# A change to a kernel

A Trainium2 kernel in raw Bass. Each change is traced through the code before it is run; then its result is given, and at the end why.

## The inputs

From the reference program:

~~~python
kernel_name = 'mk_xattn_ffn_d1_seqx_r4_1ac5d1'
~~~

The reference program's inputs, by name, type and shape:

~~~text
x: float32 [8, 256, 512]
ctx_2048: float32 [8, 256, 512]
_lenS2: int32 [8]
L0_xattn_w_q: float32 [512, 512]
L0_xattn_b_q: float32 [512]
L0_xattn_w_k: float32 [512, 512]
L0_xattn_b_k: float32 [512]
L0_xattn_w_v: float32 [512, 512]
L0_xattn_b_v: float32 [512]
L0_xattn_w_k_img: float32 [512, 512]
L0_xattn_b_k_img: float32 [512]
L0_xattn_w_v_img: float32 [512, 512]
L0_xattn_b_v_img: float32 [512]
L0_xattn_w_o: float32 [512, 512]
L0_xattn_b_o: float32 [512]
L0_xattn_g_q: float32 [512]
L0_xattn_g_k: float32 [512]
L0_xattn_g_k_img: float32 [512]
L0_ffn_router_weight: float32 [8, 512]
L0_ffn_router_bias: float32 [8]
L0_ffn_gate_up_proj: float32 [8, 512, 1024]
L0_ffn_gate_up_proj_bias: float32 [8, 1024]
L0_ffn_down_proj: float32 [8, 512, 512]
L0_ffn_down_proj_bias: float32 [8, 512]
~~~

## The kernel

This version passes the check below. Parts that the changes do not touch are left out, as marked.

~~~python
from contextlib import ExitStack
import numpy as np
import concourse.bass as bass
from concourse import mybir
F32 = mybir.dt.float32
F32R = mybir.dt.float32r
BF16 = mybir.dt.bfloat16
U32 = mybir.dt.uint32
I32 = mybir.dt.int32
ALU = mybir.AluOpType
ACT = mybir.ActivationFunctionType
AX = mybir.AxisListType.X
B = 8
S = 256
D = 512
NH = 16
# ... lines 17 to 20 left out
LN_EPS = 1e-5
# ... lines 22 to 24 left out
LIMIT = 7.0
NT = 23
ER = 2048
RW = 520
SKIP = 4096
TR = NE * ER // 128
GW = 2048
DW = 2056
def program(nc, x, ctxT, wqkvo, bias, bd3, rwT, wga, wgb, wd, cst, cm, out):
# ... lines 34 to 38 left out
    with ExitStack() as top:
# ... lines 40 to 48 left out
        def pe(fn, *waits):
            return op("tensor", fn, *waits)
        def dve(fn, *waits):
            return op("vector", fn, *waits)
        def act(fn, *waits):
            return op("scalar", fn, *waits)
        def pool(fn, *waits):
            return op("gpsimd", fn, *waits)
        def dma(eng, key, fn, *waits):
            if key not in dsem:
                dsem[key] = top.enter_context(nc.semaphore(f"d_{key}"))
# ... lines 60 to 63 left out
        def load(key, dst, src, *waits, eng="sync"):
            return dma(eng, key, lambda e: e.dma_start(dst, src), *waits)
        def sb(ctx, name, shape, dt=F32):
            return ctx.enter_context(nc.sbuf_tensor(name, shape, dt))
        bank = [top.enter_context(nc.psum_tensor(f"bank{i}", [128, 512], F32)) for i in range(8)]
        free = [[] for _ in range(8)]
        ident = sb(top, "ident", [128, 128])
# ... lines 71 to 75 left out
        half = sb(top, "half", [128, 2])
# ... lines 77 to 81 left out
        t_rw = load("rw", rw[:], rwT)
# ... lines 83 to 102 left out
        def mm3(o, lh, ll, rh, rl):
            def emit(e):
                n = len(lh)
                last = None
                for c in range(n):
                    for j, (a, b) in enumerate(((lh[c], rh[c]), (lh[c], rl[c]), (ll[c], rh[c]))):
                        last = nc.tensor.matmul(o, a, b, start=(c == 0 and j == 0), stop=(c == n - 1 and j == 2))
                return last
            return emit
        def transposes(o, src, n, np_=128, w=128):
            def emit(e):
                for k in range(n):
                    last = nc.tensor.transpose(o[:, k * np_:(k + 1) * np_], src[:, k * w:(k + 1) * w],
# ... lines 116 to 118 left out
        def split_psum(hi, lo, src, ready, *waits):
            th = act(lambda e: e.activation(hi, src, ACT.Copy), ready, *waits)
            tl = dve(lambda e: e.tensor_tensor(lo, src, hi.bitcast(F32), ALU.subtract), th)
# ... lines 122 to 131 left out
        with ExitStack() as ctx:
            WH = [sb(ctx, f"wh{i}", [128, C * D], F32R) for i in range(3)] + [whi3]
# ... lines 134 to 163 left out
            def load_batch(b):
                p = b % 2
                x_in[b] = load(f"x{p}", xt[p][:], x[b * S:(b + 1) * S, :].rearrange("(t p) d -> p t d", p=128), x_free[p])
                c_in[b] = load(f"c{p}", cr[p][:], ctxT[b], *c_free[p])
# ... lines 168 to 170 left out
            def load_w(i, p, *waits):
                return load(f"w{p}", wraw[p][:], wqkvo[i], *waits)
            def split_w(i, p, ready):
                th = act(lambda e: e.activation(WH[i][:], wraw[p][:], ACT.Copy), ready)
                tl = dve(lambda e: e.tensor_tensor(WL[i][:], wraw[p][:], WH[i][:].bitcast(F32), ALU.subtract), th)
# ... lines 176 to 193 left out
            def layer_norm(b):
                p = b % 2
                for t in range(2):
                    s_ = dve(lambda e, t=t: e.bn_stats(st6[:, t, :], xt[p][:, t, :]), x_in[b], ln_free[0])
                for t in range(2):
                    a_ = dve(lambda e, t=t: e.bn_aggr(mv[:, t, :], st6[:, t, :]), s_)
                v_ = dve(lambda e: e.tensor_scalar(ve[:], mv[:, :, 1], LN_EPS, None, ALU.add), a_)
                r_ = pool(lambda e: e.tensor_tensor(rs[:], ve[:], half[:], ALU.pow), v_, t_half)
                for t in range(2):
                    n_ = dve(lambda e, t=t: e.tensor_scalar(hn[t][:], xt[p][:, t, :], mv[:, t, 0:1], rs[:, t:t + 1],
                                                            ALU.subtract, ALU.mult), r_, hn_free[t])
                    ln_t[(b, t)] = n_
                ln_free[0] = n_
                x_free[p] = n_
            ln_free = [None]
            ln_t = {}
            def ln_transposes(b):
                p = b % 2
                for t in range(2):
# ... lines 213 to 216 left out
                    th, tl = split_psum(hth[p][:, :, t * 128:(t + 1) * 128], htl[p][:, :, t * 128:(t + 1) * 128],
# ... lines 218 to 220 left out
            def ctx_split(b):
                p = b % 2
                th = act(lambda e: e.activation(cth[p][:], cr[p][:], ACT.Copy), c_in[b], ct_free[p])
                tl = dve(lambda e: e.tensor_tensor(ctl[p][:], cr[p][:], cth[p][:].bitcast(F32), ALU.subtract), th)
# ... lines 225 to 235 left out
            def bd_split():
                th = act(lambda e: e.activation(bdh[:], bdr[:], ACT.Copy), t_bd)
                tl = dve(lambda e: e.tensor_tensor(bdl[:], bdr[:], bdh[:].bitcast(F32), ALU.subtract), th)
                tm = dve(lambda e: e.tensor_scalar(bdl[:], bdl[:], ML, None, ALU.mult), tl, t_cm)
                return dve(lambda e: e.scalar_tensor_tensor(out=bds[:], in0=bdh[:].bitcast(F32), scalar=MH, in1=bdl[:],
                                                            op0=ALU.mult, op1=ALU.add), tm)
# ... lines 242 to 245 left out
            def project(b, kind, t):
# ... lines 247 to 259 left out
                g = pe(mm3(bank[k][:], lh, ll, rh, rl), *ready, *w_t[kind], *free[k])
                if kind == 2:
                    a = dve(lambda e: e.tensor_tensor(vt[p][:, t * D:(t + 1) * D], bank[k][:], bi[2][:], ALU.add),
                            g, b_in, vt_free[p])
                    free[k] = [a]
# ... lines 265 to 267 left out
                a = dve(lambda e: e.tensor_tensor(pf[u][:], bank[k][:], bi[kind][:], ALU.add), g, b_in, pf_free[u])
                free[k] = [a]
                s_ = act(lambda e: e.activation(sqj[:], pf[u][:], ACT.Square, accum_out=ss[u][:]), a)
                m_ = dve(lambda e: e.tensor_scalar(ss[u][:], ss[u][:], 1.0 / D, RMS_EPS, ALU.mult, ALU.add), s_)
                r_ = pool(lambda e: e.tensor_tensor(sr[u][:], ss[u][:], half[:, 0:1], ALU.pow), m_, t_half)
                return g, (u, r_)
            def normalise(kind, u, r_):
                return dve(lambda e: e.scalar_tensor_tensor(out=pf[u][:], in0=pf[u][:], scalar=sr[u][:, 0:1],
                                                            in1=bi[3 + kind][:], op0=ALU.mult, op1=ALU.mult), r_)
            def to_heads(b, kind, t, u, n_):
                k = tbank()
                g = pe(transposes(bank[k], pf[u], 4), n_, *free[k])
                pf_free[u] = g
                src = bank[k][:].rearrange("p (c n) -> p c n", c=4)
                th, tl = split_psum(qth[kind][:, :, t * 128:(t + 1) * 128], qtl[kind][:, :, t * 128:(t + 1) * 128],
                                    src, g, qt_free[kind])
                free[k] = [th, tl]
                return th, tl
            def store_heads(b, kind, th, tl):
                dst = (qs if kind == 0 else ks)[b]
                for n, (tile, tok) in enumerate(((qth[kind], th), (qtl[kind], tl))):
                    for h4 in range(4):
                        o = dst[n].rearrange("d (h m) -> d h m", h=4)[:, h4, :]
                        i = tile[32 * h4:32 * h4 + 32, :, :].bitcast(F32).rearrange("p c n -> p (c n)")
                        z = load(f"s{kind}", o, i, tok)
                qt_free[kind] = z
# ... lines 294 to 304 stand in the diff
                gq, q1 = project(b, 0, 1)
                ht_free[p] = gq
# ... lines 307 to 309 left out
                if b + 1 < B:
                    ln_transposes(b + 1)
                gv, vv = project(b, 2, 1)
                ct_free[p] = gv
                vt_free[p] = v_out[b] = load(f"v{p}", vs[b], vt[p][:], vv)
                nk1 = normalise(1, *k1)
                store_heads(b, 0, *to_heads(b, 0, 1, q1[0], nq1))
# ... lines 317 to 324 stand in the diff
            over_a = [(done[n], count[n]) for n in ("tensor", "vector", "scalar", "gpsimd")] + \
                     [(dsem[k], dcount[k]) for k in ("s0", "s1", "v0", "v1")]
        with ExitStack() as ctx:
            qst = [sb(ctx, f"qst{i}", [128, NH, S], F32R) for i in range(3)]
# ... lines 329 to 335 stand in the diff
            oh_ = [sb(ctx, f"oh{i}", [128, C, S], F32R) for i in range(2)]
            ol_ = [sb(ctx, f"ol{i}", [128, C, S], F32R) for i in range(1)]
            xb = [sb(ctx, f"xb{i}", [128, D]) for i in range(2)]
            hr = [sb(ctx, f"hr{i}", [128, RW]) for i in range(2)]
            h2t = sb(ctx, "h2t", [128, 512])
            st6B = sb(ctx, "st6b", [128, 6])
# ... lines 342 to 347 stand in the diff
            ixf = sb(ctx, "ixf", [128, 2, 8])
            oht = sb(ctx, "oht", [128, 2, 2, NE])
# ... lines 350 to 355 left out
            M = sb(ctx, "M", [128, 2, NE], BF16)
# ... lines 357 to 363 left out
            st_in = {}
            st_free = [over_a, over_a, over_a]
            v_in = {}
            one_t = []
            for i in range(3):
                one_t.append(dve(lambda e, i=i: e.memset(kst[i][96:97, :, :].bitcast(F32), 1.0), *(over_a if i == 0 else ())))
            def load_stacks(b):
                i = b % 3
                w = list(st_free[i])
                for n, (dst, src, tok, part) in enumerate(((qst, qs, q_out, (0, 0, 1)), (kst, ks, k_out, (0, 1, 0)))):
                    for quad, plane in enumerate(part):
                        st_in[b] = load(f"st{i}", dst[i][32 * quad:32 * quad + 32, :, :].bitcast(F32)
                                        .rearrange("p h n -> p (h n)"), src[b][plane], tok[b], *w)
                v_in[b] = load(f"vb{i}", vb[i][:], vs[b], v_out[b], *w)
            mx_t = {}
            nm_t = {}
            m_in = {}
            mx_free = [over_a, over_a]
            def head(b, cb, h4):
                return h4 * 4 + cb
            def score_max(b, n):
                cb, h4 = divmod(n, 4)
                s_ = head(b, cb, h4)
                i = b % 3
                k = n % 2
                def emit(e):
                    for t in range(2):
                        last = nc.tensor.matmul(bank[k][:, t * 256:(t + 1) * 256],
                                                qst[i][0:96, s_, t * 128:(t + 1) * 128], kst[i][0:96, s_, :],
# ... lines 393 to 419 stand in the diff
            def probs(b, n):
                cb, h4 = divmod(n, 4)
                s_ = head(b, cb, h4)
                i = b % 3
                k = 2 + n % 2
                u = pn[0] % 6
                pn[0] += 1
                def emit(e):
                    for t in range(2):
                        last = nc.tensor.matmul(bank[k][:, t * 256:(t + 1) * 256],
# ... lines 430 to 436 stand in the diff
                return g
            o_t = {}
# ... lines 439 to 441 left out
            def values(b, g4):
                k = 4 + gn[0] % 2
                f = gn[0] % 2
                gn[0] += 1
                us = [pt_t[(b, 4 * g4 + j)] for j in range(4)]
                def emit(e):
                    for half_ in range(2):
                        for t in range(2):
                            for j in range(4):
                                lhs = onef[:] if half_ else vb[b % 3][:, t * D + g4 * 128 + 32 * j:t * D + g4 * 128 + 32 * j + 32]
                                last = nc.tensor.matmul(bank[k][32 * j:32 * j + 32, half_ * 256:half_ * 256 + 256], lhs,
                                                        pt[us[j][0]][:, t * 256:(t + 1) * 256],
                                                        start=(t == 0), stop=(t == 1))
                    return last
                g = pe(emit, *[u[1] for u in us], v_in[b], t_onef, *free[k])
                for u in us:
                    pt_free[u[0]] = g
                r_ = dve(lambda e: e.reciprocal(rec[0][:], bank[k][:, 256:512]), g)
                m_ = dve(lambda e: e.tensor_tensor(of[f][:], bank[k][:, 0:256], rec[0][:], ALU.mult), r_, of_free[f])
                free[k] = [m_]
                h_ = act(lambda e: e.activation(oh_[b % 2][:, g4, :], of[f][:], ACT.Copy), m_, o_free[b % 2])
                l_ = pool(lambda e: e.tensor_tensor(ol_[0][:, g4, :], of[f][:], oh_[b % 2][:, g4, :].bitcast(F32),
                                                    ALU.subtract), h_, o_free[(b + 1) % 2])
                of_free[f] = l_
                o_t[b] = (h_, l_)
                return g
            xb_free = [None, None]
            xb_in = {}
            hr_free = [None, None]
# ... lines 471 to 475 left out
            def load_x(b):
                for t in range(2):
# ... lines 478 to 484 stand in the diff
                rl = [wlo3[:, c * D:(c + 1) * D] for c in range(C)]
                g = pe(mm3(bank[k][:], lh, ll, rh, rl), *o_t[b], *w_t[3], *free[k])
                if t == 1:
                    o_free[b % 2] = g
                p_ = pool(lambda e: e.tensor_tensor(xb[t][:], xb[t][:], bo[:], ALU.add), xb_in[(b, t)], b_in)
                a_ = dve(lambda e: e.tensor_tensor(xb[t][:], bank[k][:], xb[t][:], ALU.add), g, p_)
                free[k] = [a_]
# ... lines 492 to 524 stand in the diff
                for t in range(2):
                    m_ = dve(lambda e, t=t: e.max(m8[:, t, :], lg[:, t, :]), c_)
                d_ = dve(lambda e: e.tensor_tensor(dd[:], m8[:, :, 1], m8[:, :, 0], ALU.subtract), m_)
                e_ = act(lambda e: e.activation(ee[:], dd[:], ACT.Exp), d_)
                for t in range(2):
                    i_ = dve(lambda e, t=t: e.max_index(ix[:, t, :], m8[:, t, :], lg[:, t, :]), m_)
                f_ = dve(lambda e: e.tensor_copy(ixf[:], ix[:]), i_)
                o_ = dve(lambda e: e.tensor_tensor(oht[:], IOTA, ixf[:, :, 0:2].unsqueeze(3).to_broadcast([128, 2, 2, NE]),
                                                   ALU.is_equal), f_)
                M_ = dve(lambda e: e.tensor_tensor(M[:], oht[:, :, 0, :], oht[:, :, 1, :], ALU.add), o_, rk[0])
                s_ = dve(lambda e: e.tensor_scalar(se[:], ee[:], 1.0, None, ALU.add), e_)
                w_ = dve(lambda e: e.reciprocal(wa[:], se[:]), s_)
                w2_ = dve(lambda e: e.tensor_tensor(wb[:], ee[:], wa[:], ALU.mult), w_)
                for t in range(2):
                    a_ = dve(lambda e, t=t: e.tensor_scalar(tmp8[:, t, :], oht[:, t, 0, :], wa[:, t:t + 1], None, ALU.mult), w_)
                for t in range(2):
                    y_ = dve(lambda e, t=t: e.scalar_tensor_tensor(out=hr[t][:, 512:520], in0=oht[:, t, 1, :],
                                                                   scalar=wb[:, t:t + 1], in1=tmp8[:, t, :],
                                                                   op0=ALU.mult, op1=ALU.add), a_, w2_, *([hr_free[t]]))
                for t in range(2):
                    z_ = dve(lambda e, t=t: e.tensor_copy(sc3[:, t, 0, :].bitcast(F32R), hr[t][:, 512:520]), y_, s3_free[0])
                for t in range(2):
                    z1 = dve(lambda e, t=t: e.tensor_copy(sc3[:, t, 1, :], sc3[:, t, 0, :]), z_)
                    z2 = dve(lambda e, t=t: e.tensor_tensor(sc3[:, t, 2, :], hr[t][:, 512:520], sc3[:, t, 0, :], ALU.subtract), z_)
                return M_, y_, z2
# ... lines 550 to 556 stand in the diff
                    nc.tensor.matmul(r[:, 8:16], tri[:], M[:, 1, :], start=True, stop=False)
                    nc.tensor.matmul(r[:, 8:16], ones[:], M[:, 0, :], start=False, stop=True)
                    nc.tensor.matmul(r[:, 16:24], ones[:], M[:, 0, :], start=True, stop=False)
                    return nc.tensor.matmul(r[:, 16:24], ones[:], M[:, 1, :], start=False, stop=True)
                g = pe(emit, M_, t_tri, t_ones, *free[k])
                rk[0] = g
                p_ = dve(lambda e: e.tensor_tensor(pos[:], bank[k][:, 0:16].rearrange("p (t e) -> p t e", t=2),
                                                   run[:].unsqueeze(1).to_broadcast([128, 2, NE]), ALU.add), g, t_run, run_t[0])
                n_ = dve(lambda e: e.tensor_tensor(run[:], bank[k][:, 16:24], run[:], ALU.add), p_)
                run_t[0] = n_
                free[k] = [n_]
                q_ = dve(lambda e: e.tensor_tensor(pr[:], oht[:], pos[:].unsqueeze(2).to_broadcast([128, 2, 2, NE]), ALU.mult), p_)
                r_ = dve(lambda e: e.tensor_reduce(sl[:], pr[:].rearrange("p t j e -> p (t j) e"), AX, ALU.add), q_)
                i_ = dve(lambda e: e.tensor_copy(si[b % 2][:], sl[:]), r_, si_free[b % 2])
                for t in range(2):
                    for j in range(2):
                        n = 2 * t + j
                        z = dma("gpsimd", f"sc{b % 2}", lambda e, n=n, t=t: e.indirect_dma_start(
                            slot, bass.IndirectOffsetOnAxis(ap=si[b % 2][:, n:n + 1], axis=0),
                            TOK[:, 2 * b + t:2 * b + t + 1], None), i_, t_slot)
                    hr_free[t] = load(f"hr{t}", hb[b * S + t * 128:b * S + (t + 1) * 128, :], hr[t][:], y_)
# ... lines 578 to 584 stand in the diff
                                                   sc3[:, t, :, :].rearrange("p a e -> p (a e)"), ident[:])
                    return last
                g = pe(emit, z2, *free[k])
                s3_free[0] = g
# ... lines 589 to 595 stand in the diff
                    free[k] = [d_]
                    xb_free[t] = d_
                    ob_free[t] = load(f"ob{t}", out[b * S + t * 128:b * S + (t + 1) * 128, :], ob[t][:], d_)
                s3t_free[0] = g
                base_out.append(ob_free[0])
                base_out.append(ob_free[1])
# ... lines 602 to 639 stand in the diff
        with ExitStack() as ctx:
            raw = [sb(ctx, f"raw{i}", [128, DW]) for i in range(3)]
            wh = [sb(ctx, f"eh{i}", [128, 3, GW], F32R) for i in range(2)]
            wl = [sb(ctx, f"el{i}", [128, 3, GW], F32R) for i in range(2)]
            gb = [sb(ctx, f"gb{i}", [128, 8]) for i in range(2)]
# ... lines 645 to 647 left out
            ga = [sb(ctx, f"ga{i}", [128, S]) for i in range(2)]
            up = [sb(ctx, f"up{i}", [128, S]) for i in range(2)]
# ... lines 650 to 658 left out
            tab = sb(ctx, "tab", [2 * NT, 128])
            ids = sb(ctx, "ids", [128, 2 * NT])
            ti = sb(ctx, "ti", [128, 2 * NT], U32)
# ... lines 662 to 667 left out
            b8 = sb(ctx, "b8", [128, NT, NE])
            Ei = sb(ctx, "Ei", [128, NT])
            ohE = sb(ctx, "ohE", [128, NT, NE])
            e0 = sb(ctx, "e0", [128, 1])
            pd = sb(ctx, "pd", [128, NT])
            gx = sb(ctx, "gx", [128, 2 * NT], U32)
            wx = sb(ctx, "wx", [128, NT], U32)
            ba = sb(ctx, "ba", [128, NT])
            def bc(ap, n):
                return ap.unsqueeze(2).to_broadcast([128, NT, n])
            def ch(fn, *w):
                last[0] = dve(fn, last[0], *w)
                return last[0]
            last = [run_t[0]]
            ch(lambda e: e.tensor_tensor(cn[:], run[:], EBASE, ALU.subtract), *over_b)
            ch(lambda e: e.tensor_scalar(ci[:], cn[:], 255.0, None, ALU.add))
            ch(lambda e: e.tensor_scalar(cj[:], ci[:], 8, None, ALU.logical_shift_right))
            ch(lambda e: e.tensor_copy(nt[:], cj[:]))
            ch(lambda e: e.tensor_tensor_scan(en[:], onef[:, 0:NE], nt[:], 0.0, ALU.mult, ALU.add), t_onef)
            ch(lambda e: e.tensor_tensor(sn[:], en[:], nt[:], ALU.subtract))
            ch(lambda e: e.tensor_tensor(b8[:], TI8, en[:].unsqueeze(1).to_broadcast([128, NT, NE]), ALU.is_ge))
            ch(lambda e: e.tensor_reduce(Ei[:], b8[:], AX, ALU.add))
            ch(lambda e: e.tensor_tensor(ohE[:], IT8, bc(Ei[:], NE), ALU.is_equal))
            ch(lambda e: e.tensor_scalar(gj[:], en[:], SPT, None, ALU.is_le))
            ch(lambda e: e.tensor_reduce(gk[:, 0:1], gj[:], AX, ALU.add))
            ch(lambda e: e.tensor_scalar(gj[:], IO8, gk[:, 0:1], None, ALU.is_equal))
            ch(lambda e: e.tensor_tensor(gj[:], gj[:], sn[:], ALU.mult))
            ch(lambda e: e.tensor_reduce(gk[:, 1:2], gj[:], AX, ALU.add))
            ch(lambda e: e.tensor_scalar(gk[:, 2:3], gk[:, 0:1], float(ER // 128), SPR, ALU.mult, ALU.add))
            ch(lambda e: e.scalar_tensor_tensor(out=gk[:, 3:4], in0=gk[:, 1:2], scalar=-2.0, in1=gk[:, 2:3],
                                                op0=ALU.mult, op1=ALU.add))
            ch(lambda e: e.tensor_scalar(gk[:, 2:3], gk[:, 3:4], float(TR), None, ALU.min))
            t_gi = ch(lambda e: e.tensor_copy(gi[:], gk[:, 2:3]))
            t_tab = dma("gpsimd", "tab", lambda e: e.indirect_dma_start(
                tab[:], None, slot.rearrange("(a n) o -> a (n o)", n=128),
                bass.IndirectOffsetOnAxis(ap=gi[0:2 * NT, :], axis=0)), t_gi, *over_b)
            ch(lambda e: e.tensor_scalar(e0[:], Ei[:, 0:1], -float(NE), None, ALU.add))
            ch(lambda e: e.tensor_scalar(pd[:], Ei[:], float(NE), e0[:, 0:1], ALU.is_equal, ALU.mult))
            ch(lambda e: e.tensor_tensor(Ei[:], Ei[:], pd[:], ALU.add))
            ch(lambda e: e.tensor_tensor(ohE[:], IT8, bc(Ei[:], NE), ALU.is_equal))
            ch(lambda e: e.tensor_scalar(ba[:], Ei[:], 128.0, PIDX, ALU.mult, ALU.add))
            t_wx = ch(lambda e: e.tensor_copy(wx[:], ba[:]))
            g_ids = pe(lambda e: nc.tensor.transpose(bank[0][:, 0:2 * NT], tab[:], ident[0:2 * NT, 0:2 * NT]), t_tab, *free[0])
            ch(lambda e: e.tensor_copy(ids[:], bank[0][:, 0:2 * NT]), g_ids)
            free[0] = [last[0]]
            t_ti = ch(lambda e: e.tensor_copy(ti[:], ids[:]))
# ... lines 714 to 720 stand in the diff
            w_ok = {}
            rn = [0]
# ... lines 723 to 730 left out
            def fetch_w(i, part):
                src = (wga, wgb, wd)[part]
                n = GW if part < 2 else DW
                z = gather(f"raw{part}", raw[part][:, 0:n], src, wx[:, i:i + 1], t_wx, *(raw_free[part] or ()),
                           *(over_b if i == 0 else ()))
                w_in[(i, part)] = z
            w_in = {}
# ... lines 738 to 749 stand in the diff
            x_ok = {}
            xh_free = [None, None]
            ww_free = [None, None]
            ww_t = {}
            def turn_x(i):
                p = i % 2
                for r in range(2):
                    k = 4 + r
                    g = pe(transposes(bank[k], xs[p][:, r, :], 4), xs_in[i], *free[k])
                    th, tl = split_psum(xh[p][:, :, r * 128:(r + 1) * 128], xl[p][:, :, r * 128:(r + 1) * 128],
                                        bank[k][:].rearrange("p (c n) -> p c n", c=4), g, xh_free[p])
                    free[k] = [th, tl]
                a_ = dve(lambda e: e.tensor_tensor(pw[:], xs[p][:, :, 512:520],
                                                   ohE[:, i, :].unsqueeze(1).to_broadcast([128, 2, NE]), ALU.mult), xs_in[i])
                ww_t[i] = dve(lambda e: e.tensor_reduce(ww[p][:], pw[:], AX, ALU.add), a_, ww_free[p])
                xs_free[p] = [g, a_]
                x_ok[i] = (th, tl)
# ... lines 767 to 769 left out
            up_free = [None, None]
            sg_free = [None, None]
            mn = [0]
            def gate_up(i, m):
# ... lines 774 to 778 left out
                def emit(e):
                    for h in range(2):
                        o = bank[k][:, h * 256:(h + 1) * 256]
                        for c in range(C):
                            off = (c % 2) * 1024 + h * 512 + m * 128
                            lh = wh[p][:, c // 2, off:off + 128]
# ... lines 785 to 787 left out
                            last_ = nc.tensor.matmul(o, ll, xh[p][:, c, :], start=False, stop=(c == C - 1))
                    return last_
# ... lines 790 to 805 stand in the diff
                ga_free[q] = z_
                up_free[q] = z_
                sg_free[q] = l_
                a_ok[i] = (h_, l_)
            ys_free = [None, None]
            add_t = [None]
            def down(i, r):
                p = i % 2
                k = 6 + r
                lh = [ah[p][:, c, r * 128:(r + 1) * 128] for c in range(C)]
                ll = [al[p][:, c, r * 128:(r + 1) * 128] for c in range(C)]
                rh = [wh[p][:, 2, c * D:(c + 1) * D] for c in range(C)]
                rl = [wl[p][:, 2, c * D:(c + 1) * D] for c in range(C)]
                g = pe(mm3(bank[k][:], lh, ll, rh, rl), *a_ok[i], *w_ok[(i, 2)], *free[k])
# ... lines 820 to 826 stand in the diff
            def add_rows(i, toks):
                p = i % 2
                prev = add_t[0]
                for r in range(2):
                    z = dma("gpsimd", f"add{p}", lambda e, r=r: e.indirect_dma_start(
                        out, bass.IndirectOffsetOnAxis(ap=ti[:, 2 * i + r:2 * i + r + 1], axis=0), ys[r][:], None,
                        bounds_check=T - 1, oob_is_err=False, compute_op=ALU.add), toks[r], t_ti, *(prev or base_out))
                for r in range(2):
                    ys_free[r] = z
                add_t[0] = [z]
            fetch_x(0)
            for part in range(3):
                fetch_w(0, part)
            fetch_x(1)
            for part in range(3):
                split_expert(0, part)
            turn_x(0)
            for part in range(3):
                fetch_w(1, part)
# ... lines 846 to 860 stand in the diff
                            fetch_x(i + 2)
                        split_expert(i + 1, 1)
                        if i + 2 < NT:
                            fetch_w(i + 2, 1)
                    gate_up(i, 2)
                    if i + 1 < NT:
                        split_expert(i + 1, 2)
                        if i + 2 < NT:
# ... lines 869 to 872 left out
        def drive(name):
            def body(e):
                seen = {}
                for fn, waits, sem, n in queues[name]:
                    for s, v in waits:
                        if seen.get(id(s), 0) < v:
# ... lines 879 to 888 left out
def constants():
# ... lines 890 to 901 left out
    i = np.arange(NT)
    cm[:, 136:136 + 8 * NT] = np.repeat(i, 8)
    cm[:, 320:320 + 8 * NT] = np.tile(np.arange(8), NT)
# ... lines 905 to 940 left out
~~~

## The check

Each version is built for the chip and then run in the instruction-level simulator with its race detector on. The run must end, and the outputs must be finite and agree with the reference within bounds. A version can fail by a data race, a semaphore race, a deadlock, NaN or inf, wrong values, a read of memory that it has not written, or a refusal by the build. The simulator fills memory that was never written with NaN and refuses most reads of bytes that still belong to an earlier tile. The race detector takes semaphore waits and drains, with what follows from them, as order. Queue order serves between TensorE's matmuls and transposes, except in the row-tile case below; on another engine it does not order a compute instruction's write after an earlier compute instruction's read, whatever the distance. It also counts as data races, when nothing orders them, two engines on one PSUM bank and 32-partition quadrant, reads included; two matmuls from different row tiles of one tiling mode into one bank and quadrant; and two Pool instructions in which different Q7 cores both read or both write the same 16 partitions, the cores being counted from each operand's start partition. A wait on an engine's compute instruction covers its earlier compute instructions. Most reads of SBUF or PSUM bytes last written under another tensor's name are refused, padding included.

## Change 1, to the kernel above

~~~diff
--- before.py
+++ after.py
@@ -294,11 +294,13 @@
                 (q_out if kind == 0 else k_out)[b] = z
             for b in range(B):
                 p = b % 2
-                if b + 1 < B:
-                    layer_norm(b + 1)
+                if 0 < b and b + 1 < B:
+                    load_batch(b + 1)
                 _, q0 = project(b, 0, 0)
                 _, k0 = project(b, 1, 0)
                 nq0 = normalise(0, *q0)
+                if b + 1 < B:
+                    layer_norm(b + 1)
                 _, _ = project(b, 2, 0)
                 nk0 = normalise(1, *k0)
                 to_heads(b, 0, 0, q0[0], nq0)
@@ -317,8 +319,6 @@
                 if b + 1 < B:
                     ctx_split(b + 1)
                 store_heads(b, 1, *to_heads(b, 1, 1, k1[0], nk1))
-                if b + 2 < B:
-                    load_batch(b + 2)
                 if b == 0:
                     later[0]()
                     t_bds = bd_split()
@@ -329,7 +329,7 @@
             kst = [sb(ctx, f"kst{i}", [128, NH, S], F32R) for i in range(3)]
             vb = [sb(ctx, f"vb{i}", [128, 2 * D]) for i in range(3)]
             mx = [sb(ctx, f"mx{i}", [128, 2, NH]) for i in range(2)]
-            nm = [sb(ctx, f"nm{i}", [NH, 2, 128]) for i in range(2)]
+            nm = [sb(ctx, f"nm{i}", [8, 2, 128]) for i in range(2)]
             pt = [sb(ctx, f"pt{i}", [128, 512]) for i in range(6)]
             rec = [sb(ctx, f"rec{i}", [128, S]) for i in range(1)]
             of = [sb(ctx, f"of{i}", [128, S]) for i in range(2)]
@@ -342,6 +342,8 @@
             mvB = sb(ctx, "mvb", [128, 2])
             veB = sb(ctx, "veb", [128, 1])
             rsB = sb(ctx, "rsb", [128, 1])
+            nmB = sb(ctx, "nmb", [128, 1])
+            nm_free = [None]
             lg = sb(ctx, "lg", [128, 2, NE])
             m8 = sb(ctx, "m8", [128, 2, 8])
             ix = sb(ctx, "ix", [128, 2, 8], U32)
@@ -393,27 +395,27 @@
                                                 start=True, stop=True)
                     return last
                 g = pe(emit, st_in[b], *free[k])
-                d_ = dve(lambda e: e.tensor_reduce(mx[b % 2][:, :, s_], bank[k][:].rearrange("p (t n) -> p t n", t=2),
+                d_ = dve(lambda e: e.tensor_reduce(mx[b % 2][:, :, n], bank[k][:].rearrange("p (t n) -> p t n", t=2),
                                                    AX, ALU.max), g, *mx_free[b % 2])
                 free[k] = [d_]
-                mx_t[b] = d_
-            def send_max(b):
-                k = ubank()
+                mx_t[(b, n // 8)] = d_
+            def send_max(b, half_):
+                k = 7
                 def emit(e):
                     for t in range(2):
-                        last = nc.tensor.transpose(bank[k][0:NH, t * 128:(t + 1) * 128], mx[b % 2][:, t, :], ident[:])
+                        last = nc.tensor.transpose(bank[k][0:8, t * 128:(t + 1) * 128],
+                                                   mx[b % 2][:, t, 8 * half_:8 * half_ + 8], ident[:])
                     return last
-                g = pe(emit, mx_t[b], *free[k])
-                mx_free[b % 2] = [g]
-                a_ = act(lambda e: e.activation(nm[b % 2][:].rearrange("h t n -> h (t n)"), bank[k][0:NH, 0:256],
-                                                ACT.Copy, scale=-1.0), g, m_in.get(b - 2))
+                g = pe(emit, mx_t[(b, half_)], *free[k])
+                if half_:
+                    mx_free[b % 2] = [g]
+                a_ = act(lambda e: e.activation(nm[half_][:].rearrange("h t n -> h (t n)"), bank[k][0:8, 0:256],
+                                                ACT.Copy, scale=-1.0), g, m_in.get((b - 1, half_)))
                 free[k] = [a_]
-                m_in[b] = load(f"m{b % 2}", qst[b % 3][96:97, :, :].bitcast(F32),
-                               nm[b % 2][:].rearrange("h t n -> h (t n)"), a_)
-            ub = [0]
-            def ubank():
-                ub[0] += 1
-                return 6 + (ub[0] - 1) % 2
+                row = qst[b % 3][96:97, :, :].bitcast(F32).rearrange("p (h c) n -> p c h n", c=4)
+                for j in range(2):
+                    m_in[(b, half_)] = load(f"m{half_}", row[:, 2 * half_ + j, :, :],
+                                            nm[half_][4 * j:4 * j + 4, :, :].rearrange("h t n -> h (t n)"), a_)
             pt_free = [None] * 6
             pt_t = {}
             pn = [0]
@@ -430,7 +432,7 @@
                                                 kst[i][0:97, s_, t * 128:(t + 1) * 128], qst[i][0:97, s_, :],
                                                 start=True, stop=True)
                     return last
-                g = pe(emit, st_in[b], m_in[b], one_t[2], *free[k])
+                g = pe(emit, st_in[b], m_in[(b, n // 8)], one_t[2], *free[k])
                 a_ = act(lambda e: e.activation(pt[u][:], bank[k][:], ACT.Exp, scale=SCALE), g, pt_free[u])
                 free[k] = [a_]
                 pt_t[(b, n)] = (u, a_)
@@ -478,7 +480,7 @@
                     xb_in[(b, t)] = load(f"xb{t}", xb[t][:], x[b * S + t * 128:b * S + (t + 1) * 128, :], xb_free[t],
                                          *(over_a if b == 0 else ()))
             def out_project(b, t):
-                k = ubank()
+                k = 6 + t
                 lh = [oh_[b % 2][:, c, t * 128:(t + 1) * 128] for c in range(C)]
                 ll = [ol_[0][:, c, t * 128:(t + 1) * 128] for c in range(C)]
                 rh = [whi3[:, c * D:(c + 1) * D] for c in range(C)]
@@ -492,33 +494,37 @@
                 s_ = dve(lambda e: e.bn_stats(st6B[:], xb[t][:]), a_)
                 s_ = dve(lambda e: e.bn_aggr(mvB[:], st6B[:]), s_)
                 v_ = dve(lambda e: e.tensor_scalar(veB[:], mvB[:, 1:2], LN_EPS, None, ALU.add), s_)
-                r_ = pool(lambda e: e.tensor_tensor(rsB[:], veB[:], half[:, 0:1], ALU.pow), v_)
-                h_ = dve(lambda e: e.tensor_scalar(hr[t][:, 0:512], xb[t][:], mvB[:, 0:1], rsB[:, 0:1],
-                                                   ALU.subtract, ALU.mult), r_, hr_free[t])
+                r_ = pool(lambda e: e.tensor_tensor(rsB[:], veB[:], half[:, 0:1], ALU.pow), v_, nm_free[0])
+                n_ = dve(lambda e: e.tensor_scalar(nmB[:], mvB[:, 0:1], rsB[:, 0:1], -1.0, ALU.mult, ALU.mult), r_, nm_free[0])
+                h_ = act(lambda e: e.activation(hr[t][:, 0:512], xb[t][:], ACT.Identity, scale=rsB[:, 0:1],
+                                                bias=nmB[:, 0:1]), n_, hr_free[t])
+                nm_free[0] = h_
                 x2_t[(b, t)] = a_
                 h2_t[(b, t)] = h_
             h2t_free = [None]
-            def router(b, t):
-                k = ubank()
+            def router_turn(b, t):
+                k = 7
                 g = pe(transposes(bank[k], hr[t], 4), h2_t[(b, t)], *free[k])
                 a_ = act(lambda e: e.activation(h2t[:], bank[k][:], ACT.Copy), g, h2t_free[0])
                 free[k] = [a_]
-                k2 = lgb[0]
+                h2t_t[0] = a_
+            h2t_t = [None]
+            def router(b, t):
+                k = 6
                 def emit(e):
                     for c in range(C):
-                        last = nc.tensor.matmul(bank[k2][:, t * 8:t * 8 + 8], h2t[:, c * 128:(c + 1) * 128],
+                        last = nc.tensor.matmul(bank[k][:, t * 8:t * 8 + 8], h2t[:, c * 128:(c + 1) * 128],
                                                 rw[:, c * NE:(c + 1) * NE], start=(c == 0), stop=(c == C - 1))
                     return last
-                g = pe(emit, a_, t_rw, *free[k2])
+                g = pe(emit, h2t_t[0], t_rw, *free[k])
                 h2t_free[0] = g
-                free[k2] = [g]
+                free[k] = [g]
                 lg_t[(b, t)] = g
-            lgb = [0]
             rk = [None]
             si_free = [None, None]
             pass
             def choose(b):
-                k2 = lgb[0]
+                k2 = 6
                 c_ = dve(lambda e: e.tensor_tensor(lg[:].rearrange("p t e -> p (t e)"), bank[k2][:, 0:16], RB, ALU.add),
                          lg_t[(b, 0)], lg_t[(b, 1)])
                 free[k2] = [c_]
@@ -550,7 +556,7 @@
             s3_free = [None]
             s3t_free = [None]
             def rank(b, M_, y_, z2):
-                k = ubank()
+                k = 7
                 def emit(e):
                     r = bank[k]
                     nc.tensor.matmul(r[:, 0:8], tri[:], M[:, 0, :], start=True, stop=True)
@@ -578,7 +584,7 @@
                 si_free[b % 2] = z
             run_t = [None]
             def add_bias(b, z2):
-                k = ubank()
+                k = 6
                 def emit(e):
                     for t in range(2):
                         last = nc.tensor.transpose(bank[k][0:24, t * 128:(t + 1) * 128],
@@ -589,7 +595,7 @@
                 a_ = act(lambda e: e.activation(s3t[:], bank[k][0:24, 0:256], ACT.Copy), g, s3t_free[0])
                 free[k] = [a_]
                 for t in range(2):
-                    k = ubank()
+                    k = 7 - t
                     g = pe(lambda e, t=t, k=k: nc.tensor.matmul(bank[k][:], s3t[:, t * 128:(t + 1) * 128], bds[:],
                                                                 start=True, stop=True), a_, t_bds, *free[k])
                     d_ = dve(lambda e, t=t, k=k: e.tensor_tensor(ob[t][:], bank[k][:], xb[t][:], ALU.add), g, ob_free[t])
@@ -602,38 +608,44 @@
             load_stacks(0)
             load_x(0)
             load_stacks(1)
-            hold = {}
+            load_stacks(2)
             for step in range(-1, B + 1):
                 bB, bC, bD = step + 1, step, step - 1
                 for n in range(NH):
                     if bB < B:
                         score_max(bB, n)
+                        if n == 9:
+                            send_max(bB, 0)
                     if 0 <= bC < B:
-                        gp = probs(bC, n)
+                        probs(bC, n)
+                        if n == 1:
+                            send_max(bC, 1)
                         if n >= 5 and n % 4 == 1:
                             values(bC, n // 4 - 1)
-                    if 0 <= bD < B:
-                        if n == 2:
+                    if 0 <= bD:
+                        if n == 1:
+                            gv = values(bD, 3)
+                            if bD + 3 < B:
+                                st_free[bD % 3] = [gv]
+                                load_stacks(bD + 3)
+                        elif n == 4:
                             out_project(bD, 0)
-                        if n == 3:
+                        elif n == 5:
                             out_project(bD, 1)
-                if 0 <= bC < B:
-                    gv = values(bC, 3)
-                    st_free[bC % 3] = [gv]
-                if bB < B:
-                    send_max(bB)
-                if 0 <= bD < B:
-                    router(bD, 0)
-                    router(bD, 1)
-                    M_, y_, z2 = choose(bD)
-                    rank(bD, M_, y_, z2)
-                    add_bias(bD, z2)
-                    if bD + 1 < B:
-                        load_x(bD + 1)
-                if bC >= 0 and bC + 3 < B:
-                    load_stacks(bC + 3)
-                if step == -1:
-                    load_stacks(2)
+                        elif n == 7:
+                            router_turn(bD, 0)
+                        elif n == 8:
+                            router(bD, 0)
+                            router_turn(bD, 1)
+                        elif n == 10:
+                            router(bD, 1)
+                            M_, y_, z2 = choose(bD)
+                        elif n == 12:
+                            rank(bD, M_, y_, z2)
+                        elif n == 14:
+                            add_bias(bD, z2)
+                            if bD + 1 < B:
+                                load_x(bD + 1)
             over_b = [(done[n], count[n]) for n in ("tensor", "vector", "scalar", "gpsimd")] + base_out[-2:] + \
                      [(dsem[k], dcount[k]) for k in ("sc0", "sc1", "hr0", "hr1")]
         wo_ctx.close()
@@ -714,7 +726,7 @@
             ch(lambda e: e.tensor_scalar(ids[:], ids[:], float(T - 1), None, ALU.min))
             t_gx = ch(lambda e: e.tensor_copy(gx[:], ids[:]))
             raw_free = [None] * 3
-            wh_free = [None, None]
+            wh_free = [[None] * 3, [None] * 3]
             gb_free = [None, None]
             xs_free = [[], []]
             xs_in = {}
@@ -738,12 +750,12 @@
             def split_expert(i, part):
                 p = i % 2
                 z = w_in[(i, part)]
-                th = act(lambda e: e.activation(wh[p][:, part, :], raw[part][:, 0:GW], ACT.Copy), z, wh_free[p])
+                th = act(lambda e: e.activation(wh[p][:, part, :], raw[part][:, 0:GW], ACT.Copy), z, wh_free[p][part])
                 tl = dve(lambda e: e.tensor_tensor(wl[p][:, part, :], raw[part][:, 0:GW], wh[p][:, part, :].bitcast(F32),
                                                    ALU.subtract), th)
                 toks = [th, tl]
                 if part == 2:
-                    tb = dve(lambda e: e.tensor_copy(gb[p][:], raw[2][:, GW:DW]), z, gb_free[p])
+                    tb = dve(lambda e: e.tensor_copy(gb[p][:], raw[2][:, GW:DW]), z, *(gb_free[p] or ()))
                     toks.append(tb)
                 raw_free[part] = toks
                 w_ok[(i, part)] = toks
@@ -790,16 +802,18 @@
                 g = pe(emit, *x_ok[i], *w_ok[(i, 0)], *w_ok[(i, 1)], *free[k])
                 if m == C - 1:
                     xh_free[p] = g
+                    wh_free[p][0] = wh_free[p][1] = g
                 tb = w_ok[(i, 2)][2]
                 g_ = dve(lambda e: e.tensor_scalar(ga[q][:], bank[k][:, 0:256], gb[p][:, m:m + 1], LIMIT, ALU.add, ALU.min),
                          g, tb, ga_free[q])
                 s_ = act(lambda e: e.activation(sg[q][:], ga[q][:], ACT.Sigmoid, scale=ALPHA), g_, sg_free[q])
-                u_ = dve(lambda e: e.tensor_scalar(up[q][:], bank[k][:, 256:512], gb[p][:, 4 + m:5 + m], LIMIT, ALU.add,
-                                                   ALU.min), up_free[q])
-                free[k] = [u_]
-                gb_free[p] = u_
-                v_ = dve(lambda e: e.tensor_scalar(up[q][:], up[q][:], -LIMIT, 1.0, ALU.max, ALU.add), u_)
-                y_ = dve(lambda e: e.tensor_tensor(up[q][:], up[q][:], ga[q][:], ALU.mult), v_)
+                u_ = act(lambda e: e.activation(up[q][:], bank[k][:, 256:512], ACT.Identity, bias=gb[p][:, 4 + m:5 + m]),
+                         g, tb, up_free[q])
+                free[k] = [u_, g_]
+                gb_free[p] = (u_, g_)
+                v_ = dve(lambda e: e.tensor_scalar(up[q][:], up[q][:], LIMIT, -LIMIT, ALU.min, ALU.max), u_)
+                y_ = dve(lambda e: e.scalar_tensor_tensor(out=up[q][:], in0=up[q][:], scalar=1.0, in1=ga[q][:],
+                                                          op0=ALU.add, op1=ALU.mult), v_, g_)
                 z_ = dve(lambda e: e.tensor_tensor(sg[q][:], up[q][:], sg[q][:], ALU.mult), y_, s_)
                 h_ = act(lambda e: e.activation(ah[p][:, m, :], sg[q][:], ACT.Copy), z_, a_free[p])
                 l_ = dve(lambda e: e.tensor_tensor(al[p][:, m, :], sg[q][:], ah[p][:, m, :].bitcast(F32), ALU.subtract), h_)
@@ -820,7 +834,7 @@
                 a_ = act(lambda e: e.activation(ys[r][:], bank[k][:], ACT.Copy, scale=ww[p][:, r:r + 1]), g, ww_t[i], ys_free[r])
                 free[k] = [a_]
                 if r == 1:
-                    wh_free[p] = g
+                    wh_free[p][2] = g
                     a_free[p] = g
                     ww_free[p] = a_
                 return a_
@@ -846,15 +860,15 @@
             for i in range(NT + 1):
                 if i < NT:
                     gate_up(i, 0)
-                if i > 0:
-                    toks = [down(i - 1, 0), down(i - 1, 1)]
-                    add_rows(i - 1, toks)
-                if i < NT:
                     if i + 1 < NT:
                         split_expert(i + 1, 0)
                         if i + 2 < NT:
                             fetch_w(i + 2, 0)
                     gate_up(i, 1)
+                if i > 0:
+                    toks = [down(i - 1, 0), down(i - 1, 1)]
+                    add_rows(i - 1, toks)
+                if i < NT:
                     if i + 1 < NT:
                         turn_x(i + 1)
                         if i + 2 < NT:
~~~

### Trace

1. Inventory of the hunks, in order.
   - Phase A: `load_batch(b + 1)` moves to the head of the iteration, and `layer_norm(b + 1)` moves after `normalise(0, *q0)`.
   - `nm` becomes `[8, 2, 128]`. New `nmB` is [128,1] fp32, with a token `nm_free`.
   - `score_max` writes `mx[..., n]`. `send_max` works by half, on bank 7, with two DMAs on key `m{half_}`.
   - `probs` waits on `m_in[(b, n // 8)]`.
   - `out_project` uses bank 6 + t. The LN result goes through an ACT Identity. The router is split over banks 7 and 6.
   - `choose`, `rank` and `add_bias` get fixed banks 6, 7 and 6/7.
   - The step loop is rescheduled: the `bD` work is spread over n = 1..14, and `values(.,3)` moves to the next step.
   - Phase C: `wh_free` is kept per part, `u_` moves to ACT, `gb_free` is a pair, and `down` moves after `gate_up(i, 1)`.

2. Phase A order. Old: `load_batch(b + 2)` at the end of trip b. New: `load_batch(b + 1)` at the head of trip b for b ≥ 1. Trip 1 loads batch 2 and trip 6 loads batch 7; the old trips 0 and 5 did so at their ends. The set of loads is the same. `layer_norm(b + 1)` needs `x_in[b + 1]`: in trip 1 that is batch 2, loaded at the head of the same trip. `ln_transposes(b + 1)` still comes later in the trip. Closed on the printed lines.

3. Indices of the maxima. With n = 4·cb + h4, half 0 holds cb 0 and 1. After the transpose, partition 4j + h4 of `nm` holds cb = 2·half_ + j. The row view `(h c) n -> p c h n` places head h·4 + c, which equals `head` = h4·4 + cb. For half 1, j = 1: c = 3, partitions 4 to 7, n = 12..15. The values land on the right heads.

4. Semaphore `m0`: two DMAs of 16 per batch, with the token taken after the second, so the values are 32, 64 and so on. Could batch 1's increments meet a wait for 32? Batch 1's loads follow `a_`, which waits on `m_in.get((b - 1, half_))`, so 32 is complete first. The same wait protects `nm[half_]` from being overwritten while it is read. Closed.

5. `mx`: `send_max(bB, 0)` at n = 9 reads columns 0..7 and waits on the token of n = 7; the DVE writes of columns 8 and 9 are disjoint. `mx_free` is set by half 1 at n = 1 of the next step, and buffer b%2 is written again only one step later. `probs(bC, 8)` needs half 1, sent at n = 1. Closed.

6. `pt`, six slots. `probs` of n = 0 and 1 in step s run before `values(bD, 3)`; with bD's 12..15 live, that is 4 + 2 = 6. The probs at n = 2 reuses the slot of bD's n = 12 and finds `pt_free` set by `values(bD, 3)` at n = 1. At n = 5, `values(bC, 0)` frees slots 0..3 before n = 6 reuses the first. Closed.

7. `st_free[bD % 3] = [gv]` is set after `values(bD, 3)`. Every score, prob and value matmul of that batch is earlier on TensorE, and a wait on `gv` covers them. `load_stacks(bD + 3)` is emitted at step bD + 1, while its scores come at step bD + 2. Closed.

8. Phase B banks 6 and 7. Each use passes through `*free[k]`: `send_max` ends with `[a_]`, `out_project` with `[a_]`, `router_turn` with `[a_]`, `router` with `[g]`, `choose` with `[c_]`. The second router matmul group uses columns 8..15 with start, which by the Trainium skill (PSUM) clears written bits and not data, so columns 0..7 survive. Closed.

9. `nmB`: DVE writes it after `r_` and `nm_free[0]`; ACT reads it after `n_`; Pool rewrites `rsB` only after `nm_free[0]`. Operands are SBUF pointer scalars, legal for ACT. The first write precedes the first read. Closed.

10. `oh_` and `ol_` under the new schedule. `ol_` has one buffer: `range(1)`. `values` writes `ol_[0][:, g4, :]` on Pool after `h_, o_free[(b + 1) % 2]`, and only `out_project` with `t == 1` sets `o_free[b % 2] = g`. Does that token exist when `values(bC, 0)` is emitted? Step 1 has bC = 1, bD = 0.
    - n = 4: `out_project(0, 0)`; t = 0, so no token is set.
    - n = 5: the `bC` block comes first. `values(1, 0)` takes `o_free[(1 + 1) % 2]` = `o_free[0]`, which batch 0's `out_project` has not yet set.
    - n = 5, then the `bD` block: `out_project(0, 1)` reads `ol_[0][:, c, 128:256]` for c = 0..3 and only then sets `o_free[0]`.

    The old code ran the projections at n = 2 and 3, ahead of `values` at n = 5.

11. Does another wait order these two accesses? The Pool write follows `h_`, then `m_`, `r_` and the values matmuls `g`. On TensorE, `out_project(0, 1)` stands after that `g`, so the Pool chain does not cover it. In the other direction, `out_project(0, 1)` waits on `o_t[0]` (the tokens of `values(0, 3)`), `w_t[3]` and `free[7]` (the ACT token of `send_max(1, 1)`), none of which includes this Pool instruction. `out_project(0, 0)` is before `g` and so is ordered. The c = 0 plane, columns 128..255, is therefore read by TensorE and written by Pool with nothing between. If Pool lands first, batch 0's residual plane becomes batch 1's. The pattern recurs in later steps: at step 2, `o_free[1]` is likewise unset by batch 1.

12. `oh_` has two buffers, so batch 1 writes `oh_[1]` while batch 0 reads `oh_[0]`. No clash there.

13. Phase C, `u_` on ACT reads bank k at 256..511 while `g_` on DVE reads 0..255 of the same bank; the Trainium skill (PSUM) names read against read as a collision. `u_` waits on `g, tb, up_free`, not `g_`. On the ACT queue, though, `s_` stands before it and waits on `g_`, and that wait is passed first. Ordered. `free[k] = [u_, g_]` covers both readers.

14. `wh_free[p][0]` and `[1]` are set at m = C − 1 of `gate_up`, and `[2]` by `down` r = 1. `down(i - 1, .)` is now after `gate_up(i, 1)`, while `split_expert(i + 1, 2)` comes after `gate_up(i, 2)`, so its token is set. `split_expert(i + 1, 0)` uses the slot of i − 1, whose gate_up is finished in emission. Closed.

15. Weighing: space grows by a few bytes and the operands are legal, so nothing printed points to a build refusal. No wait cycle appears in the schedule. The fault of steps 10 and 11 holds on every schedule, since no wait joins the Pool write of `ol_` and the TensorE read; a wrong value would be only its possible consequence. The forecast is a data race on `ol_[0]` in step 1.

Verdict before the run: it fails with a data race (chance of passing: 4 in 100).

### Result

The version failed with a data race.

~~~text
RaceCondition: Single-core race (core 0)
WRITE(ol0) without proper synchronization with prior op READ(ol0) which is PE instruction #991, but this WRITE is only synchronized with PE instructions through #988.
Prior Instruction I-1190 :  PE Matmult out=[dt.float32@bank7_set:[[512, 128], [1, 512]]] in=[dt.float32r@wohi_set:[[2048, 128], [1, 512]], dt.float32r@ol0_set+128:[[1024, 128], [1, 128]]] start_tensor_calc=False stop_tensor_calc=False tile_size=(128, 128) tile_position=(0, 0) 
Current Instruction I-10259 :  PL TensorTensor wait:S[done_scalar]>=125 out=[dt.float32r@ol0_set:[[1024, 128], [1, 256]]] in=[dt.float32@of0_set:[[256, 128], [1, 256]], dt.float32@oh1_set:[[1024, 128], [1, 256]]] op=AluOpType.subtract  update:S[done_gpsimd]++1
~~~

## Trying a fix

Step 10 found it: Pool's subtract into `ol0`, reading `oh1` and so from `values(1, 0)`, is ordered only through PE #988, while PE #991, the `bank7` matmul of `out_project(0, 1)`, reads `ol0`. The token must be set before n = 5, as the old order did.

~~~diff
--- before.py
+++ after.py
@@ -629,7 +629,7 @@
                                 st_free[bD % 3] = [gv]
                                 load_stacks(bD + 3)
+                        elif n == 3:
+                            out_project(bD, 0)
                         elif n == 4:
-                            out_project(bD, 0)
-                        elif n == 5:
                             out_project(bD, 1)
                         elif n == 7:
~~~

`out_project(bD, 1)` is now emitted at n = 4, so `values(bC, 0)` at n = 5 takes its token from `o_free[(bC + 1) % 2]`, in every step. `values(bD, 3)` at n = 1 still precedes both projections, and `send_max` leaves bank 7 at n = 1. All waits point to earlier emissions, so no cycle appears, and no space is added. The remaining risk is a later race in the rescheduled phases that the first one hid. Chance of passing: 87 in 100.

The patched version passed the check.

The run confirms that moving the projections clears the reported race and that no other fault shows; the patched version was not run on a chip. It cures the fault and keeps the reschedule, giving up one n of distance from `values(bD, 3)`. A second `ol_` buffer would be another place, at a cost in space. The forecast's "in every step" is too wide: step 0 projects nothing, so `values(0, 0)` has no earlier read to wait for.

## Why change 1 failed

The deciding rule comes from the code: Python takes the token when `values` is emitted, so a token that its reader sets later gives no wait. Before the change, both projections were emitted at n = 2 and 3, which set the token ahead of `values` at n = 5. The Trainium skill's architecture page calls unsynchronised engine access to one memory a real hazard, so a chip could multiply batch 1's residual into batch 0; not run.

The trace in hindsight. Steps 10 and 11 decided it, and they hold. The result settles that neither `h_` nor any other wait covers the read. Step 2 is wrong to say "Closed on the printed lines": it rested on left-out lines for the loads of batches 0 and 1 and for `c_free`; step 10 did so for the initial `o_free`, which the message bears out. The patched version keeps the other changes that steps 2 to 9 and 12 to 14 closed, and its pass agrees with them in the simulator.

To carry over. When a reschedule changes the order in which a reader of a reused tile and the next writer of its bytes are emitted, check at the writer's emission that the free token it takes was already set by that reader, or that another wait orders the write after the read. A first write, with no earlier read or write of its bytes, needs no free token for those bytes; the PSUM bank, row-tile and Pool partition pairs that the check names still need order.
